# A change to a kernel

A Trainium2 kernel in raw Bass. Each change is traced through the code before it is run; then its result is given, and at the end why.

## The inputs

From the reference program:

~~~python
kernel_name = 'mk_pixart_seq_d4_seqx_r8_6cc8f3'
~~~

The reference program's inputs, by name, type and shape:

~~~text
x: float32 [32, 100, 128]
cond_1024: float32 [32, 128]
ctx_1024: float32 [32, 1444, 128]
L0_xcond_W_mod: float32 [128, 768]
L0_xcond_b_mod: float32 [768]
L0_xcond_W_qkv: float32 [128, 384]
L0_xcond_b_qkv: float32 [384]
L0_xcond_W_proj: float32 [128, 128]
L0_xcond_b_proj: float32 [128]
L0_xcond_W_qc: float32 [128, 128]
L0_xcond_b_qc: float32 [128]
L0_xcond_W_kvc: float32 [128, 256]
L0_xcond_b_kvc: float32 [256]
L0_xcond_W_cproj: float32 [128, 128]
L0_xcond_b_cproj: float32 [128]
L0_xcond_W_mlp1: float32 [128, 512]
L0_xcond_b_mlp1: float32 [512]
L0_xcond_W_mlp2: float32 [512, 128]
L0_xcond_b_mlp2: float32 [128]
L1_xcond_ln1_g: float32 [128]
L1_xcond_ln1_b: float32 [128]
L1_xcond_aff1_w: float32 [128, 256]
L1_xcond_aff1_b: float32 [256]
L1_xcond_ln2_g: float32 [128]
L1_xcond_ln2_b: float32 [128]
L1_xcond_aff2_w: float32 [128, 256]
L1_xcond_aff2_b: float32 [256]
L1_xcond_sa_qw: float32 [128, 128]
L1_xcond_sa_qb: float32 [128]
L1_xcond_sa_kw: float32 [128, 128]
L1_xcond_sa_kb: float32 [128]
L1_xcond_sa_vw: float32 [128, 128]
L1_xcond_sa_vb: float32 [128]
L1_xcond_sa_ow: float32 [128, 128]
L1_xcond_sa_ob: float32 [128]
L1_xcond_ca_qw: float32 [128, 128]
L1_xcond_ca_qb: float32 [128]
L1_xcond_ca_kw: float32 [128, 128]
L1_xcond_ca_kb: float32 [128]
L1_xcond_ca_vw: float32 [128, 128]
L1_xcond_ca_vb: float32 [128]
L1_xcond_ca_ow: float32 [128, 128]
L1_xcond_ca_ob: float32 [128]
L1_xcond_ffn_w1: float32 [128, 512]
L1_xcond_ffn_b1: float32 [512]
L1_xcond_ffn_w2: float32 [512, 128]
L1_xcond_ffn_b2: float32 [128]
L2_xcond_ln_gamma: float32 [128]
L2_xcond_ln_beta: float32 [128]
L2_xcond_Wq: float32 [128, 128]
L2_xcond_Wk: float32 [128, 128]
L2_xcond_Wv: float32 [128, 128]
L2_xcond_router_W: float32 [384, 3]
L2_xcond_router_b: float32 [3]
L2_xcond_e_w1: float32 [3, 384, 256]
L2_xcond_e_b1: float32 [3, 256]
L2_xcond_e_w2: float32 [3, 256, 128]
L2_xcond_e_b2: float32 [3, 128]
L2_xcond_gate_w1: float32 [384, 128]
L2_xcond_gate_b1: float32 [128]
L2_xcond_gate_w2: float32 [128, 128]
L2_xcond_gate_b2: float32 [128]
L2_xcond_out_w: float32 [128, 128]
L2_xcond_out_b: float32 [128]
L3_xcond_adaln_w: float32 [128, 768]
L3_xcond_adaln_b: float32 [768]
L3_xcond_qkv_w: float32 [128, 384]
L3_xcond_qkv_b: float32 [384]
L3_xcond_sa_proj_w: float32 [128, 128]
L3_xcond_sa_proj_b: float32 [128]
L3_xcond_q_w: float32 [128, 128]
L3_xcond_q_b: float32 [128]
L3_xcond_kv_w: float32 [128, 256]
L3_xcond_kv_b: float32 [256]
L3_xcond_ca_proj_w: float32 [128, 128]
L3_xcond_ca_proj_b: float32 [128]
L3_xcond_fc1_w: float32 [128, 512]
L3_xcond_fc1_b: float32 [512]
L3_xcond_fc2_w: float32 [512, 128]
L3_xcond_fc2_b: float32 [128]
~~~

## The kernel

This version passes the check below. Parts that the changes do not touch are left out, as marked.

~~~python
import concourse.bass as bass
from concourse import mybir
from contextlib import ExitStack
F32 = mybir.dt.float32
BF16 = mybir.dt.bfloat16
ACT = mybir.ActivationFunctionType
ALU = mybir.AluOpType
AX = mybir.AxisListType
P = 128
B = 32
N = 100
S = 1444
T = B * N
HEADS = 16
HD = P // HEADS
CH = 4 * N
NCH = T // CH
BANK = 512
KTS = [min(128, S - k) for k in range(0, S, 128)]
PAIRS = HEADS // 2
Q_PARTS = (0, 0, 1, 1, 0, 2)
K_PARTS = (0, 1, 0, 1, 2, 0)
SLOTS = len(Q_PARTS)
SROWS = 16 * SLOTS
MROWS = 6
ROWS = SROWS + MROWS
VW = HD + 1
SCALE = float(HD) ** -0.5
LAG = 3
class Ctx:
    pass
def wait(eng, sem, value):
    if isinstance(value, int) and value <= 0:
        return
    eng.wait_ge(sem, value)
class Batch:
    def __init__(self, i, off, lag):
        self.i, self.off, self.lag = i, off, lag
        self.b, self.s, self.r = i * lag + off, off % lag, i + off // lag
    def prev(self):
        return Batch(self.i, self.off - 1, self.lag)
def tok(buf, c, n=CH):
    return buf[:, bass.ds(c * n, n)]
# ... lines 44 to 51 left out
        for k, (w, src) in enumerate(zip(weights, sources)):
# ... lines 53 to 117 left out
def setup_phase(g, x, cond):
    nc = g.nc
    with ExitStack() as st:
        sem = Sems(g, st)
        xin = st.enter_context(nc.sbuf_tensor("xin", [N, B, P], F32))
        cin = st.enter_context(nc.sbuf_tensor("cin", [B, P], F32))
        loaded, cleared, diag, consts = sem("x_loaded"), sem("cleared"), sem("diagonal"), sem("constants")
        turned, copied, cturned, ctanh, ccopied = sem("x_turned"), sem("x_copied"), sem("cond_turned"), sem("cond_tanh"), sem("cond_copied")
        PER = 4
        with nc.Block() as block:
            @block.sync
            def _(sp):
                sp.dma_start(xin[:, :, :], x.rearrange("b n p -> n b p")).then_inc(loaded, 16)
                sp.dma_start(cin[:, :], cond).then_inc(loaded, 16)
            @block.gpsimd
            def _(pool):
                nc.gpsimd.memset(g.ident[:, :], 0.0).then_inc(cleared, 1)
                pool.wait_ge(cleared, 1)
                nc.gpsimd.affine_select(out=g.ident[:, :], in_=g.ident[:, :], compare_op=ALU.not_equal, fill=1.0,
                                        base=0, pattern=[[-1, P]], channel_multiplier=1).then_inc(diag, 1)
                nc.gpsimd.memset(g.meaner[:, :], 1.0 / P).then_inc(consts, 1)
                nc.gpsimd.memset(g.zero[:, :], 0.0).then_inc(consts, 1)
                nc.gpsimd.memset(g.eps6[:, :], 1e-6).then_inc(consts, 1)
            @block.tensor
            def _(pe):
                pe.wait_ge(diag, 1)
                pe.wait_ge(loaded, 32)
                nc.tensor.transpose(g.ps[:, 7 * BANK:7 * BANK + B], cin[:, :], g.ident[0:B, 0:B]).then_inc(cturned, 1)
                pe.wait_ge(ccopied, 1)
                for b in range(B):
                    at = (b // PER) * BANK + (b % PER) * N
                    nc.tensor.transpose(g.ps[:, at:at + N], xin[:, b, :], g.ident[0:N, 0:N]).then_inc(turned, 1)
            @block.vector
            def _(dve):
                dve.wait_ge(cturned, 1)
                nc.vector.tensor_copy(g.condT[:, :], g.ps[:, 7 * BANK:7 * BANK + B]).then_inc(ccopied, 1)
                dve.wait_ge(ctanh, 1)
                nc.vector.tensor_scalar(g.csilu[:, :], g.csilu[:, :], 0.5, 0.5, ALU.mult, ALU.add).then_inc(ccopied, 1)
                dve.wait_ge(ccopied, 2)
                nc.vector.tensor_tensor(g.csilu[:, :], g.csilu[:, :], g.condT[:, :], ALU.mult).then_inc(ccopied, 1)
                with dve.Fori(0, NCH) as c:
                    dve.wait_ge(turned, PER * (c + 1))
                    nc.vector.tensor_copy(tok(g.xT, c), bank(g, c)).then_inc(copied, 1)
            @block.scalar
# ... lines 162 to 172 stand in the diff
                for dst, src in loads:
                    sp.dma_start(dst, src, allow_slow_non_contiguous=True).then_inc(loaded, 16)
                sp.wait_ge(loaded, 16 * len(loads))
            @block.tensor
            def _(pe):
# ... lines 178 to 185 stand in the diff
                    nc.vector.tensor_scalar(out, g.ps[:, i * BANK:i * BANK + B], bias, 1.0 if one else 0.0,
                                            ALU.add, ALU.add).then_inc(ready, 1)
def l1_mod_phase(g, pairs):
    nc = g.nc
    with ExitStack() as st:
        sem = Sems(g, st)
        done = sem("mod_folded")
        with nc.Block() as block:
            @block.vector
            def _(dve):
                n = 0
                for gamma, beta, ln_g, ln_b in pairs:
                    nc.vector.scalar_tensor_tensor(out=beta, in0=gamma, scalar=ln_b, in1=beta,
                                                   op0=ALU.mult, op1=ALU.add).then_inc(done, 1)
                    n += 1
                    dve.wait_ge(done, n)
                    nc.vector.tensor_scalar(gamma, gamma, ln_g, None, ALU.mult).then_inc(done, 1)
                    n += 1
def project_phase(g, src, xn, eps, mod, projections, residual=None, norm=True, attn=None):
    nc = g.nc
    with ExitStack() as st:
# ... lines 207 to 212 stand in the diff
        mean_full, var_full, var_read = sem("mean_full"), sem("var_full"), sem("var_read")
        normed, modulated = sem("normed"), sem("modulated")
        full = [sem(f"proj_full{i}") for i in range(npart)]
# ... lines 216 to 227 left out
        with nc.Block() as block:
# ... lines 229 to 258 left out
            def _(act):
                if attn:
                    act_attention_close(g, act, attn, A)
                if norm:
                    act_square(g, act, xn, sq, centered, squared)
                    act_std(g, act, sq, var_read, std_ready)
                for i in range(npart):
# ... lines 266 to 271 stand in the diff
            def _(sp):
                for i, (w, bias, dram, scale) in enumerate(projections):
                    sp_parts_out(g, sp, parts[i], dram, low[i], stored[i])
class attention_close_sems:
    def __init__(self, sem):
        self.recip, self.divided, self.o_ready = sem("reciprocal"), sem("divided"), sem("o_ready")
        self.full, self.bank_read, self.gated = sem("out_full"), sem("out_read"), sem("x_gated")
# ... lines 279 to 308 left out
        g.nc.scalar.activation(tok(g.den, c), bank(g, c), ACT.Identity, bias=attn["b"]).then_inc(A.bank_read, 1)
def mlp_phase(g, attn, eps, mod, w1, b1, w2, b2, gelu, gate):
    nc = g.nc
    with ExitStack() as st:
        sem = Sems(g, st)
        xn = st.enter_context(nc.sbuf_tensor(f"xn{g.serial}", [P, T], F32))
# ... lines 315 to 324 left out
        with nc.Block() as block:
# ... lines 326 to 355 left out
            def _(act):
# ... lines 357 to 359 left out
                for m in range(4):
                    with act.Fori(0, NCH) as c:
                        act.wait_ge(h_full[m], c + 1)
                        if m == 0:
                            act.wait_ge(modulated, B)
                        nc.scalar.activation(tok(hidden[m], c), bank(g, c), gelu,
                                             bias=b1[:, m:m + 1]).then_inc(h_ready[m], 1)
                if gate is not None:
# ... lines 368 to 373 stand in the diff
    nk = sum(kts)
# ... lines 375 to 377 left out
    MT = HEADS * 3 if cross else HEADS // 4
    S1 = 9 if cross else 1
    ST_BANK, O_BANK, M_BANK, S1_BANK = 0, 4 * BANK, 5 * BANK, 7 * BANK
    PREP_AT = [1] if not cross else [3, 4, 5, 6, 7, 8, 10, 12, 14] if ln_eps else [0, 1, 2, 3, 4, 5, 8, 11, 14]
    LAST_M, TURN_M, STD_AT = H2 - 8, H2 - 8, H2 - 3
    with ExitStack() as st:
        sem = Sems(g, st)
        sb = lambda name, shape, dt=F32: st.enter_context(nc.sbuf_tensor(f"{name}_{g.serial}", shape, dt))
        vals = [sb(f"vals{s}", [P, len(kts), HEADS, VW]) for s in range(LAG)]
        probs = [sb(f"probs{s}", [P, 8 * N]) for s in range(2)]
        spare = sb("spare", [1, 2])
        osb = [sb(f"osb{s}", [P, CH]) for s in range(LAG)]
        maxima = sb("maxima", [N, MT if cross else HEADS])
        rowmax = sb("rowmax", [N, HEADS]) if cross else maxima
        negmax = sb("negmax", [HEADS, N])
        nparts = sb("nparts", [HEADS, 3, N], BF16)
# ... lines 394 to 404 left out
        slots = lambda name: [sem(f"{name}{s}") for s in range(LAG)]
# ... lines 406 to 411 left out
        qst_loaded, neg_loaded = slots("qstack_loaded"), slots("negmax_loaded")
        m_full, m_read, rowmax_ready, neg_steps = sem("max_full"), sem("max_read"), sem("rowmax_ready"), sem("negmax_steps")
        st_full, exp_done, pv_done = sem("scores_full"), sem("exp_done"), sem("pv_done")
        o_read, o_moved = sem("o_read"), slots("o_moved")
        ones, zeros, ctx_std = sem("ones"), sem("zeros"), sem("ctx_std")
        set_up = 1 + LAG * (2 if cross else 1)
# ... lines 418 to 458 left out
        def pe_turn_max(k):
            b, s, r = k.b, k.s, k.r
            if cross:
                wait(g.pe, rowmax_ready, b + 1)
            else:
                wait(g.pe, m_read, (MT + 1) * b + MT)
            nc.tensor.transpose(ps[0:HEADS, M_BANK:M_BANK + N], rowmax[:, :], g.ident[0:N, 0:N]).then_inc(m_full, 1)
# ... lines 466 to 496 left out
        def pe_batch(k3, k2=None, k1=None):
# ... lines 498 to 568 left out
        def act_batch(k3, k2=None, k1=None, k0=None):
            for n in range(H2):
                act_exp(k3, n)
                if k0 is not None and ln_eps is not None and n == STD_AT:
                    act_ctx_std(k0)
                if k1 is not None and n in PREP_AT:
                    act_prep(k1, PREP_AT.index(n))
# ... lines 576 to 609 left out
        def dve_negmax(k):
# ... lines 611 to 618 left out
            nc.vector.tensor_copy(nparts[:, 0, :], negmax[:, :]).then_inc(neg_steps, 1)
            wait(dve, neg_steps, 4 * b + 1)
            nc.vector.tensor_tensor(negmax[:, :], negmax[:, :], nparts[:, 0, :], ALU.subtract).then_inc(neg_steps, 1)
            wait(dve, neg_steps, 4 * b + 2)
            nc.vector.tensor_copy(nparts[:, 1, :], negmax[:, :]).then_inc(neg_steps, 1)
            wait(dve, neg_steps, 4 * b + 3)
            nc.vector.tensor_tensor(nparts[:, 2, :], negmax[:, :], nparts[:, 1, :], ALU.subtract).then_inc(neg_steps, 1)
        def dve_out(k):
# ... lines 627 to 633 stand in the diff
                for t in range(MT):
                    dve_max(k2, t)
                if cross:
                    dve_rowmax(k2)
                dve_negmax(k2)
            if k0 is not None and ln_eps is not None:
# ... lines 640 to 645 left out
        def pool_norm(k):
# ... lines 647 to 701 left out
        def sp_negmax(k):
            b, s, r = k.b, k.s, k.r
            sp = g.sp
            wait(sp, neg_steps, 4 * b + 4)
            for e in range(2):
                for part in range(3):
                    at = SROWS + 3 * e + part
                    sp.dma_start(g.qst[s][at:at + 1, :, N * e:N * e + N], nparts[e:HEADS:2, part, :]).then_inc(neg_loaded[s], 16)
        def sp_out(k):
# ... lines 711 to 715 left out
            src = g.oscr[s].rearrange("(c r) (a n) -> a c r n", r=32, n=N)
# ... lines 717 to 720 left out
        def sp_batch(k0, k3, k2, k1):
            if cross and k0 is not None:
                sp_load_ctx(k0)
            if k1 is not None:
                sp_stacks(k1)
            if k2 is not None:
                sp_negmax(k2)
            if k3 is not None:
# ... lines 729 to 734 stand in the diff
                g.pe = pe
                pe.wait_ge(ones, set_up)
                for b in range(2):
                    for t in range(S1):
                        pe_prep(known(b), t)
# ... lines 740 to 750 stand in the diff
                act.wait_ge(ones, set_up)
                for b in range(2):
                    if ln_eps is not None:
                        act_ctx_std(known(b))
                    for t in range(S1):
# ... lines 756 to 765 stand in the diff
                g.dve = dve
                nc.vector.memset(ps[:, O_BANK:O_BANK + CH], 0.0).then_inc(ones, 1)
                for s in range(LAG):
                    if cross:
                        nc.vector.memset(vals[s][:, len(kts) - 1, :, :], 0.0).then_inc(zeros, 1)
                        nc.vector.memset(vals[s][:, 0:len(kts) - 1, :, HD:VW], 1.0).then_inc(ones, 1)
                        dve.wait_ge(zeros, s + 1)
                    nc.vector.memset(vals[s][0:kts[-1], len(kts) - 1, :, HD:VW], 1.0).then_inc(ones, 1)
                if ln_eps is not None:
                    nc.vector.memset(meanvar[:, :, :], 1.0).then_inc(ones, 1)
                    dve.wait_ge(ones, set_up + 1)
                    for b in range(2):
# ... lines 778 to 787 stand in the diff
                g.pool = pool
                for b in range(2):
# ... lines 790 to 800 stand in the diff
            @block.sync
            def _(sp):
                g.sp = sp
                if cross:
# ... lines 805 to 814 stand in the diff
def l2_query_phase(g, nx, u, gamma, beta, eps, wq, wkT):
    nc = g.nc
    with ExitStack() as st:
        sem = Sems(g, st)
        sq = st.enter_context(nc.sbuf_tensor(f"sq{g.serial}", [P, T], F32))
# ... lines 820 to 825 left out
            def _(pe):
                pe_linear(g, pe, [g.meaner[:, :]], [lambda c: tok(g.xT, c)], None, 1, None, mean_full)
                pe_linear(g, pe, [g.meaner[:, :]], [lambda c: tok(sq, c)], squared, 1, centered, var_full)
                pe_linear(g, pe, [wq], [lambda c: tok(nx, c)], affine, 1, var_read, q_full)
                pe_linear(g, pe, [wkT], [lambda c: tok(sq, c)], q_read, 1, q_read, u_full)
            @block.vector
            def _(dve):
                dve_center(g, dve, g.xT, nx, mean_full, centered)
                dve_variance(g, dve, sq, eps, var_full, var_read)
                dve_normalize(g, dve, nx, sq, std_ready, rstd_ready, normed)
                with dve.Fori(0, NCH) as c:
                    dve.wait_ge(normed, c + 1)
                    nc.vector.tensor_scalar(tok(nx, c), tok(nx, c), gamma, beta, ALU.mult, ALU.add).then_inc(affine, 1)
# ... lines 839 to 848 left out
def l2_attention_phase(g, u):
    nc, ps = g.nc, g.ps
    kts = KTS
    full = len(kts) - 1
    T_BANK, P_BANK, E_BANK = 3 * BANK, 5 * BANK, 7 * BANK
    with ExitStack() as st:
        sem = Sems(g, st)
        sb = lambda name, shape, dt=F32: st.enter_context(nc.sbuf_tensor(f"{name}_{g.serial}", shape, dt))
# ... lines 857 to 864 left out
        s_full, mx_done, nmx_done, exp_done, inv_done, p_norm = (sem("scores_full"), sem("max_done"), sem("negmax_done"),
                                                                 sem("exp_done"), sem("inverse_done"), sem("normalized"))
        p_full, p_read, e_full, e_read = sem("pturned_full"), sem("pturned_read"), sem("evidence_full"), sem("evidence_read")
# ... lines 868 to 890 left out
        def pe_evidence(pe, k):
            b, s, r = k.b, k.s, k.r
            wait(pe, p_norm, b + 1)
            for t in range(3):
                wait(pe, p_read, 3 * b + max(t - 1, 0))
                for i, kt in enumerate(range(4 * t, 4 * t + 4)):
                    o = P_BANK + BANK * (t % 2) + N * i
                    n = kts[kt]
                    ins = nc.tensor.transpose(ps[0:n, o:o + N], pq[s][:, 128 * kt:128 * kt + n], g.ident[0:N, 0:N])
# ... lines 900 to 902 left out
            for kt, n in enumerate(kts):
                ins = nc.tensor.matmul(ps[:, E_BANK:E_BANK + N], ctok[s][0:n, kt, :], pT[s][0:n, kt, :],
                                       start=(kt == 0), stop=(kt == full))
            ins.then_inc(e_full, 1)
        def act_scores(act, k):
            b, s, r = k.b, k.s, k.r
            for t in range(3):
# ... lines 910 to 930 stand in the diff
            wait(dve, exp_done, b + 1)
            nc.vector.reciprocal(inv[s][:, :], total[s][:, :]).then_inc(inv_done, 1)
            wait(dve, inv_done, b + 1)
            nc.vector.tensor_scalar(pq[s][:, :], pq[s][:, :], inv[s][:, 0:1], None, ALU.mult).then_inc(p_norm, 1)
        def dve_evidence(dve, k):
# ... lines 936 to 942 stand in the diff
                    ins = nc.vector.tensor_copy(pT[s][:, 4 * t:4 * t + 4, :], src)
                else:
                    nc.vector.tensor_copy(pT[s][:, 4 * t:4 * t + 3, :], src[:, 0:3, :])
                    ins = nc.vector.tensor_copy(pT[s][0:kts[-1], full, :], src[0:kts[-1], 3, :])
                ins.then_inc(p_read, 1)
        def dve_out(dve, k):
            b, s, r = k.b, k.s, k.r
            wait(dve, e_full, b + 1)
# ... lines 951 to 1012 stand in the diff
    with ExitStack() as st:
        sem = Sems(g, st)
        sb = lambda name: st.enter_context(nc.sbuf_tensor(f"{name}_{g.serial}", [P, T], F32))
        probs = [sb(f"router{e}") for e in range(E)]
        top, h0, h1, routed, term = sb("top"), sb("h0"), sb("h1"), sb("routed"), sb("term")
        ev = g.den
# ... lines 1019 to 1026 left out
        y_full, y_read, added = ([sem(f"expert_{n}{e}") for e in range(E)] for n in ("full", "read", "added"))
        g1_full, g1_read, g2_full, g2_read = sem("gate1_full"), sem("gate1_read"), sem("gate2_full"), sem("gate2_read")
        o_full, o_read, x_done = sem("delta_full"), sem("delta_read"), sem("x_done")
# ... lines 1030 to 1119 left out
            def _(pool):
                for e in range(1, E):
                    with pool.Fori(0, NCH) as c:
                        pool.wait_ge(y_read[e], c + 1)
                        nc.gpsimd.tensor_tensor(tok(routed, c), tok(routed, c), tok(term, c), ALU.add).then_inc(added[e], 1)
def output_phase(g, out):
    nc = g.nc
    PER = 4
    with ExitStack() as st:
        sem = Sems(g, st)
# ... lines 1130 to 1133 left out
            def _(pe):
                for b in range(B):
                    nc.tensor.transpose(g.ps[0:N, b * P:b * P + P], g.xT[:, b * N:b * N + N], g.ident[:, :]).then_inc(turned, 1)
            @block.vector
            def _(dve):
                for c in range(NCH):
                    dve.wait_ge(turned, PER * (c + 1))
                    nc.vector.tensor_copy(xout[:, PER * c:PER * c + PER, :],
                                          g.ps[0:N, c * BANK:c * BANK + BANK].rearrange("p (b f) -> p b f", f=P)).then_inc(copied, 1)
            @block.sync
            def _(sp):
                for c in range(NCH):
                    sp.wait_ge(copied, c + 1)
                    sp.dma_start(out[PER * c:PER * c + PER, :, :].rearrange("b n p -> n b p"),
                                 xout[:, PER * c:PER * c + PER, :]).then_inc(stored, 16)
                sp.wait_ge(stored, 16 * NCH)
def weight(w):
    return w.rearrange("(k p) m -> p k m", p=P)
def stack_scope(g, stack):
    nc = g.nc
# ... lines 1154 to 1171 stand in the diff
        g.serial += 1
        sb = lambda name, shape: st.enter_context(nc.sbuf_tensor(f"{name}_{pre}", shape, F32))
        A = lambda n: a[f"{pre}_xcond_{names[n]}"] if isinstance(names[n], str) else names[n]
        stack_scope(g, st)
        loads = []
# ... lines 1177 to 1182 left out
        if l1:
            get = lambda n: a[f"L1_xcond_{n}"]
            qkv = [load(f"w{n}", get(f"sa_{n}w"), [P, P])[:, :] for n in "qkv"]
# ... lines 1186 to 1199 left out
        else:
            get = lambda n: a[f"{pre}_xcond_{names[n]}"]
            wqkv, bqkv = load("wqkv", get("qkv"), [P, 3 * P]), load("bqkv", row(get("bqkv")), [P, 3])
            qkv = [wqkv[:, P * i:P * i + P] for i in range(3)]
# ... lines 1204 to 1211 left out
            w2, b2 = load("w2", weight(get("w2")), [P, 4, P]), load("b2", row(get("b2")), [P, 1])
            bmod = load("bmod", row(get("bmod")), [P, 6])
# ... lines 1214 to 1220 stand in the diff
        cross_close = dict(w=cwo[:, :], b=cbo[:, 0:1], vb=cqkvb[2], gate=None)
# ... lines 1222 to 1228 stand in the diff
        mlp_phase(g, cross_close, eps, (mul2, add2), lambda m: w1[:, P * m:P * m + P], b1, lambda m: w2[:, m, :],
                  b2[:, 0:1], ACT.Gelu if l1 else ACT.Gelu_apprx_tanh, gate2)
def router_layer(g, a):
    nc = g.nc
    get = lambda n: a[f"L2_xcond_{n}"]
    with ExitStack() as st:
        sb = lambda name, shape: st.enter_context(nc.sbuf_tensor(f"{name}_L2", shape, F32))
        loads = []
# ... lines 1237 to 1241 left out
        wq, wk, wv = (load(n, get(n), [P, P]) for n in ("Wq", "Wk", "Wv"))
# ... lines 1243 to 1258 left out
                def _(pe):
                    nc.tensor.transpose(g.ps[:, 0:P], wk[:, :], g.ident[:, :]).then_inc(turned, 1)
                @block.vector
                def _(dve):
                    dve.wait_ge(turned, 1)
                    nc.vector.tensor_copy(wkT[:, :], g.ps[:, 0:P]).then_inc(copied, 1)
# ... lines 1265 to 1267 left out
        l2_experts_phase(g, nx, dict(wv=wv[:, :], router=router, rb=rb, w1=w1[:].rearrange("p (e k) r -> p e k r", e=3),
                                     b1=b1, w2=w2[:].rearrange("p (e k) r -> p e k r", e=3), b2=b2, g1=g1, gb1=gb1[:, 0:1],
                                     g2=g2[:, :], gb2=gb2[:, 0:1], out=ow[:, :], ob=ob[:, 0:1]))
def program(nc, a, out, layers=(0, 1, 2, 3)):
    g = Ctx()
    g.nc, g.serial = nc, 0
    g.ctx = a["ctx_1024"]
# ... lines 1275 to 1280 stand in the diff
        g.ps = st.enter_context(nc.psum_tensor("ps", [P, 8 * BANK], F32))
        g.xT, g.oT, g.den = sb("xT", [P, T]), sb("oT", [P, T]), sb("den", [P, T])
        g.ident, g.meaner = sb("ident", [P, P]), sb("meaner", [P, P])
        g.eps6, g.zero = sb("eps6", [P, 1]), sb("zero", [P, 1])
        g.condT, g.csilu = sb("condT", [P, B]), sb("csilu", [P, B])
# ... lines 1286 to 1314 left out
~~~

## The check

Each version is built for the chip and then run in the instruction-level simulator with its race detector on. The run must end, and the outputs must be finite and agree with the reference within bounds. A version can fail by a data race, a semaphore race, a deadlock, NaN or inf, wrong values, a read of memory that it has not written, or a refusal by the build. The simulator fills memory that was never written with NaN and refuses most reads of bytes that still belong to an earlier tile.

## Change 1, to the kernel above

~~~diff
--- before.py
+++ after.py
@@ -162,11 +162,11 @@
             def _(act):
                 act.wait_ge(ccopied, 1)
                 nc.scalar.activation(g.csilu[:, :], g.condT[:, :], ACT.Tanh, scale=0.5).then_inc(ctanh, 1)
-def load_phase(g, loads, mods):
+def load_phase(g, loads, mods, clear_stacks=False):
     nc = g.nc
     with ExitStack() as st:
         sem = Sems(g, st)
-        loaded, full, ready = sem("weights_loaded"), sem("mod_full"), sem("mod_ready")
+        loaded, full, ready, stacks_set = sem("weights_loaded"), sem("mod_full"), sem("mod_ready"), sem("stacks_set")
         with nc.Block() as block:
             @block.sync
             def _(sp):
@@ -178,8 +178,17 @@
                 pe.wait_ge(loaded, 16 * len(loads))
                 for i, (out, w, src, bias, one) in enumerate(mods):
                     nc.tensor.matmul(g.ps[:, i * BANK:i * BANK + B], w, src, start=True, stop=True).then_inc(full, 1)
+            @block.gpsimd
+            def _(pool):
+                if clear_stacks:
+                    for s in range(LAG):
+                        nc.gpsimd.memset(g.qst[s][:, :, :], 0.0).then_inc(stacks_set, 1)
+                    nc.gpsimd.memset(g.kst[1][:, :, 0:2 * CH], 0.0).then_inc(stacks_set, 1)
             @block.vector
             def _(dve):
+                if clear_stacks:
+                    nc.vector.memset(g.kst[0][SROWS:ROWS, :, 0:LAG * CH], 1.0).then_inc(stacks_set, 1)
+                    nc.vector.memset(g.kst[2][:, :, 0:2 * CH], 0.0).then_inc(stacks_set, 1)
                 dve.wait_ge(loaded, 16 * len(loads))
                 for i, (out, w, src, bias, one) in enumerate(mods):
                     dve.wait_ge(full, i + 1)
@@ -207,6 +216,7 @@
         sem = Sems(g, st)
         sq = st.enter_context(nc.sbuf_tensor(f"sq{g.serial}", [P, T], F32))
         npart = len(projections)
+        stacks_set = sem("stacks_set")
         parts = [st.enter_context(nc.sbuf_tensor(f"parts{g.serial}_{i}", [P, 3, T], BF16)) for i in range(npart)]
         A = attention_close_sems(sem) if attn else None
         centered, squared, std_ready, rstd_ready = sem("centered"), sem("squared"), sem("std_ready"), sem("rstd_ready")
@@ -266,6 +276,10 @@
                     act_split(g, act, sq, parts[i], f_ready[i], high[i], rest[i], middle[i])
             @block.gpsimd
             def _(pool):
+                if attn:
+                    for s in range(LAG):
+                        nc.gpsimd.memset(g.kst[s][SROWS:ROWS, :, :], 1.0).then_inc(stacks_set, 1)
+                    pool.wait_ge(stacks_set, LAG)
                 for i in range(npart):
                     pool_split(g, pool, sq, parts[i], high[i], rest[i], middle[i], low[i])
             @block.sync
@@ -368,6 +382,263 @@
                     with act.Fori(0, NCH) as c:
                         act.wait_ge(y_full, c + 1)
                         nc.scalar.activation(tok(xn, c), bank(g, c), ACT.Identity, bias=b2).then_inc(y_read, 1)
+def self_attention_phase(g, wv, xn):
+    nc, ps = g.nc, g.ps
+    GB, G = CH // N, NCH
+    H = 2 * GB
+    MT = GB * HEADS // 4
+    LAST_M, TURN_M = 5, 5
+    LD = 16 * SLOTS
+    ST_BANK, O_BANKS, M_BANK = 0, (4 * BANK, 7 * BANK), 5 * BANK
+    V_BANK = M_BANK + BANK
+    with ExitStack() as st:
+        sem = Sems(g, st)
+        sb = lambda name, shape, dt=F32: st.enter_context(nc.sbuf_tensor(f"{name}_{g.serial}", shape, dt))
+        qextra = sb("qextra", [ROWS, PAIRS, 2 * CH], BF16)
+        queries = [g.kst[1], g.kst[2], qextra]
+        keys = g.kst[0]
+        vals = [sb(f"vals{s}", [N, GB, HEADS, VW]) for s in range(LAG)]
+        xb = [sb(f"xb{s}", [P, CH]) for s in range(LAG)]
+        probs = [sb(f"probs{s}", [P, 8 * N]) for s in range(2)]
+        osb = [sb(f"osb{s}", [P, HEADS // 4, GB, N]) for s in range(LAG)]
+        maxima = sb("maxima", [N, GB, HEADS])
+        negmax = sb("negmax", [HEADS, CH])
+        nparts = sb("nparts", [HEADS, 3, CH], BF16)
+        slots = lambda name: [sem(f"{name}{s}") for s in range(LAG)]
+        set_up, cleared, tokens_ready = sem("set_up"), sem("extra_stack_cleared"), sem("tokens_ready")
+        v_full, v_read = sem("values_full"), sem("values_read")
+        q_loaded, k_loaded, neg_loaded, o_moved = slots("q_loaded"), slots("k_loaded"), slots("negmax_loaded"), slots("o_moved")
+        m_full, m_read, neg_steps = sem("max_full"), sem("max_read"), sem("negmax_steps")
+        st_full, exp_done, pv_done, o_read = sem("scores_full"), sem("exp_done"), sem("pv_done"), sem("o_read")
+        SET_UP = len(O_BANKS) + LAG
+        tiles_by = lambda n: min(MT, -(-MT * (n + 1) // LAST_M))
+        def pe_tokens_values(k):
+            wait(g.pe, tokens_ready, k.b + 1)
+            wait(g.pe, m_read, (MT + 1) * k.b + MT)
+            for bb in range(GB):
+                ins = nc.tensor.matmul(ps[0:N, V_BANK + P * bb:V_BANK + P * bb + P], xb[k.s][:, N * bb:N * bb + N],
+                                       wv, start=True, stop=True)
+            ins.then_inc(v_full, 1)
+        def pe_max(k, t):
+            b, s, r = k.b, k.s, k.r
+            if t == 0:
+                wait(g.pe, k_loaded[s], LD * (r + 1))
+                wait(g.pe, q_loaded[s], 2 * LD * (r + 1))
+            wait(g.pe, m_read, (MT + 1) * b + max(t - 1, 0))
+            if t == 1:
+                wait(g.pe, v_read, b)
+            bb = t // 4
+            for i in range(4):
+                h = 4 * (t % 4) + i
+                o = M_BANK + BANK * (t % 2) + N * i
+                q0, k0 = CH * (h % 2) + N * bb, CH * s + N * bb
+                ins = nc.tensor.matmul(ps[0:N, o:o + N], queries[s][0:SROWS, h // 2, q0:q0 + N],
+                                       keys[0:SROWS, h // 2, k0:k0 + N], start=True, stop=True)
+            ins.then_inc(m_full, 1)
+        def pe_turn_max(k):
+            wait(g.pe, m_read, (MT + 1) * k.b + MT)
+            for bb in range(GB):
+                ins = nc.tensor.transpose(ps[0:HEADS, M_BANK + N * bb:M_BANK + N * bb + N], maxima[:, bb, :], g.ident[0:N, 0:N])
+            ins.then_inc(m_full, 1)
+        def pe_scores(k, n):
+            b, s, r = k.b, k.s, k.r
+            bb, hf = n // 2, n % 2
+            if n == 0:
+                wait(g.pe, neg_loaded[s], 16 * MROWS * (r + 1))
+            else:
+                wait(g.pe, exp_done, H * b + n - 1)
+            k0 = CH * s + N * bb
+            for jj in range(4):
+                o = ST_BANK + (2 * hf + jj // 2) * BANK + 2 * N * (jj % 2)
+                both = queries[s][0:ROWS, 4 * hf + jj, 0:2 * CH].rearrange("p (e n) -> p e n", e=2)[:, :, N * bb:N * bb + N]
+                ins = nc.tensor.matmul(ps[0:N, o:o + 2 * N].rearrange("p (e n) -> p e n", e=2),
+                                       keys[0:ROWS, 4 * hf + jj, k0:k0 + N], both, start=True, stop=True)
+            ins.then_inc(st_full, 1)
+        def pe_values(k, n):
+            b, s, r = k.b, k.s, k.r
+            bb, hf = n // 2, n % 2
+            if hf == 0:
+                wait(g.pe, o_read, GB * b + bb - 1)
+            if n == 0:
+                wait(g.pe, v_read, b + 1)
+            wait(g.pe, exp_done, H * b + n + 1)
+            for i in range(8):
+                h = 8 * hf + i
+                q = 32 * (h % 4)
+                o = O_BANKS[bb % 2] + N * (h // 4)
+                ins = nc.tensor.matmul(ps[q:q + VW, o:o + N], vals[s][:, bb, h, :], probs[hf][0:N, N * i:N * i + N],
+                                       start=(hf == 0 and i < 4), stop=True, skip_group_check=True)
+            ins.then_inc(pv_done, 1)
+        def pe_group(k3, k2=None):
+            done = 0
+            for n in range(H):
+                pe_scores(k3, n)
+                if k2 is not None:
+                    for t in range(done, tiles_by(n)):
+                        pe_max(k2, t)
+                    done = tiles_by(n)
+                if n:
+                    pe_values(k3, n - 1)
+                if k2 is not None and n == TURN_M:
+                    pe_turn_max(k2)
+                    pe_tokens_values(k2)
+            pe_values(k3, H - 1)
+        def act_values(k):
+            wait(g.act, v_full, k.b + 1)
+            nc.scalar.activation(vals[k.s][:, :, :, 0:HD],
+                                 ps[0:N, V_BANK:V_BANK + GB * P].rearrange("p (b h d) -> p b h d", b=GB, h=HEADS),
+                                 ACT.Copy).then_inc(v_read, 1)
+        def act_group(k3, k2=None):
+            for n in range(H):
+                hf = n % 2
+                wait(g.act, st_full, H * k3.b + n + 1)
+                wait(g.act, pv_done, H * k3.b + max(n - 1, 0))
+                src = ps[0:N, (2 * hf) * BANK:(2 * hf + 2) * BANK].rearrange("p (k n) -> p k n", k=2)[:, :, 0:CH]
+                nc.scalar.activation(probs[hf][0:N, :].rearrange("p (k n) -> p k n", k=2), src, ACT.Exp).then_inc(exp_done, 1)
+                if k2 is not None and n == TURN_M + 1:
+                    act_values(k2)
+        def dve_max(k, t):
+            wait(g.dve, m_full, (MT + 1) * k.b + t + 1)
+            at, c = M_BANK + BANK * (t % 2), 4 * (t % 4)
+            nc.vector.tensor_reduce(maxima[:, t // 4, c:c + 4], ps[0:N, at:at + CH].rearrange("p (h k) -> p h k", h=4),
+                                    AX.X, ALU.max).then_inc(m_read, 1)
+        def dve_negmax(k):
+            b, dve = k.b, g.dve
+            wait(dve, m_full, (MT + 1) * (b + 1))
+            wait(dve, neg_steps, 4 * b)
+            nc.vector.tensor_scalar(negmax[:, :], ps[0:HEADS, M_BANK:M_BANK + CH], -1.0, None, ALU.mult).then_inc(m_read, 1)
+            wait(dve, m_read, (MT + 1) * (b + 1))
+            p = k.prev()
+            wait(dve, neg_loaded[p.s], 16 * MROWS * (p.r + 1))
+            nc.vector.tensor_copy(nparts[:, 0, :], negmax[:, :]).then_inc(neg_steps, 1)
+            wait(dve, neg_steps, 4 * b + 1)
+            nc.vector.tensor_tensor(negmax[:, :], negmax[:, :], nparts[:, 0, :], ALU.subtract).then_inc(neg_steps, 1)
+            wait(dve, neg_steps, 4 * b + 2)
+            nc.vector.tensor_copy(nparts[:, 1, :], negmax[:, :]).then_inc(neg_steps, 1)
+            wait(dve, neg_steps, 4 * b + 3)
+            nc.vector.tensor_tensor(nparts[:, 2, :], negmax[:, :], nparts[:, 1, :], ALU.subtract).then_inc(neg_steps, 1)
+        def dve_out(k, bb):
+            wait(g.dve, pv_done, H * k.b + 2 * bb + 2)
+            o = O_BANKS[bb % 2]
+            nc.vector.tensor_copy(osb[k.s][:, :, bb, :], ps[:, o:o + CH].rearrange("p (a n) -> p a n", n=N)).then_inc(o_read, 1)
+        def dve_group(k3, k2=None):
+            if k3 is None:
+                for t in range(MT):
+                    dve_max(k2, t)
+                dve_negmax(k2)
+                return
+            done = 0
+            for n in range(H):
+                if k2 is not None:
+                    for t in range(done, tiles_by(n)):
+                        dve_max(k2, t)
+                    done = tiles_by(n)
+                if n % 2 == 0 and n:
+                    dve_out(k3, n // 2 - 1)
+                if k2 is not None and n == TURN_M:
+                    dve_negmax(k2)
+            dve_out(k3, GB - 1)
+        def pool_tokens(k):
+            wait(g.pool, v_full, k.b - LAG + 1)
+            nc.gpsimd.tensor_tensor(xb[k.s][:, :], tok(xn, k.b), g.zero[:, 0:1].to_broadcast([P, CH]), ALU.add).then_inc(tokens_ready, 1)
+        def sp_stacks(k):
+            b, s, r, sp = k.b, k.s, k.r, g.sp
+            wait(sp, st_full, H * (b - LAG + 1))
+            for slot, part in enumerate(Q_PARTS):
+                for e in range(2):
+                    src = g.qscr[:, part, bass.ds(b * CH, CH)].rearrange("(j q) n -> q j n", q=16)[8 * e:8 * e + 8]
+                    at = 16 * slot + 8 * e
+                    sp.dma_start(queries[s][at:at + 8, :, CH * e:CH * e + CH], src).then_inc(q_loaded[s], 16)
+            for slot, part in enumerate(K_PARTS):
+                src = g.kall[:, part, bass.ds(b * CH, CH)].rearrange("(j q) n -> q j n", q=16)
+                sp.dma_start(keys[16 * slot:16 * slot + 16, :, CH * s:CH * s + CH], src).then_inc(k_loaded[s], 16)
+        def sp_negmax(k):
+            s, sp = k.s, g.sp
+            wait(sp, neg_steps, 4 * k.b + 4)
+            for e in range(2):
+                for part in range(3):
+                    at = SROWS + 3 * e + part
+                    sp.dma_start(queries[s][at:at + 1, :, CH * e:CH * e + CH], nparts[e:HEADS:2, part, :]).then_inc(neg_loaded[s], 16)
+        def sp_out(k):
+            b, s, r, sp = k.b, k.s, k.r, g.sp
+            wait(sp, o_read, GB * (b + 1))
+            sp.dma_start(g.oself[s], osb[s][:, :, :, :].rearrange("p a b n -> p (a b n)")).then_inc(o_moved[s], 16)
+            wait(sp, o_moved[s], 144 * r + 16)
+            src = g.oself[s].rearrange("(c r) (a n) -> a c r n", r=32, n=CH)
+            for a in range(4):
+                sp.dma_start(g.oT[32 * a:32 * a + 32, bass.ds(b * CH, CH)], src[a, :, 0:HD, :]).then_inc(o_moved[s], 16)
+                sp.dma_start(g.den[32 * a:32 * a + 32, bass.ds(b * CH, CH)],
+                             src[a, :, HD:HD + 1, :].to_broadcast([4, HD, CH])).then_inc(o_moved[s], 16)
+        def sp_group(k3, k2, k1):
+            if k1 is not None:
+                sp_stacks(k1)
+            if k2 is not None:
+                sp_negmax(k2)
+            sp_out(k3)
+        at = lambda i, off: Batch(i, off, LAG)
+        known = lambda b: Batch(0, b, LAG) if b < G else None
+        loops = (G - 2) // LAG
+        with nc.Block() as block:
+            @block.tensor
+            def _(pe):
+                g.pe = pe
+                pe.wait_ge(set_up, SET_UP)
+                for t in range(MT):
+                    pe_max(known(0), t)
+                pe_turn_max(known(0))
+                pe_tokens_values(known(0))
+                pe_group(known(0), known(1))
+                with pe.Fori(0, loops) as i:
+                    for u in range(1, LAG + 1):
+                        pe_group(at(i, u), at(i, u + 1))
+                pe_group(known(G - 1))
+            @block.scalar
+            def _(act):
+                g.act = act
+                act.wait_ge(set_up, SET_UP)
+                act_values(known(0))
+                act_group(known(0), known(1))
+                with act.Fori(0, loops) as i:
+                    for u in range(1, LAG + 1):
+                        act_group(at(i, u), at(i, u + 1))
+                act_group(known(G - 1))
+            @block.vector
+            def _(dve):
+                g.dve = dve
+                nc.vector.memset(qextra[:, :, :], 0.0).then_inc(cleared, 1)
+                for o in O_BANKS:
+                    nc.vector.memset(ps[:, o:o + CH], 0.0).then_inc(set_up, 1)
+                for s in range(LAG):
+                    nc.vector.memset(vals[s][:, :, :, HD:VW], 1.0).then_inc(set_up, 1)
+                dve_group(None, known(0))
+                dve_group(known(0), known(1))
+                with dve.Fori(0, loops) as i:
+                    for u in range(1, LAG + 1):
+                        dve_group(at(i, u), at(i, u + 1))
+                dve_group(known(G - 1))
+            @block.gpsimd
+            def _(pool):
+                g.pool = pool
+                for b in range(LAG):
+                    pool_tokens(known(b))
+                for b in range(LAG, G):
+                    pool_tokens(known(b))
+            @block.sync
+            def _(sp):
+                g.sp = sp
+                sp_stacks(known(0))
+                sp_stacks(known(1))
+                sp_negmax(known(0))
+                sp.wait_ge(cleared, 1)
+                for b in range(G):
+                    if b == 1:
+                        with sp.Fori(0, loops - 1) as i:
+                            for u in range(1, LAG + 1):
+                                sp_group(at(i, u), at(i, u + 1), at(i, u + 2))
+                    if not 1 <= b <= LAG * (loops - 1):
+                        sp_group(known(b), known(b + 1), known(b + 2))
+                for s in range(LAG):
+                    sp.wait_ge(o_moved[s], 144 * len(range(s, G, LAG)))
 def attention_phase(g, cross, wk=None, kb=None, wv=None, ln_eps=None, xn=None):
     nc, ps = g.nc, g.ps
     kts = KTS if cross else [N]
@@ -627,7 +898,6 @@
             b, s, r = k.b, k.s, k.r
             dve = g.dve
             wait(dve, pv_done, H2 * (b + 1))
-            wait(dve, o_moved[s], 144 * r)
             nc.vector.tensor_copy(osb[s][:, :], ps[:, O_BANK:O_BANK + CH]).then_inc(o_read, 1)
         def dve_batch(k3, k2=None, k0=None):
             if k2 is not None:
@@ -729,6 +999,7 @@
                 sp_out(k3)
         at = lambda i, off: Batch(i, off, LAG)
         known = lambda b: Batch(0, b, LAG) if 0 <= b < B else None
+        loops = (B - 2) // LAG - 1
         with nc.Block() as block:
             @block.tensor
             def _(pe):
@@ -740,11 +1011,12 @@
                 for t in range(MT):
                     pe_max(known(0), t)
                 pe_turn_max(known(0))
-                with pe.Fori(0, (B - 2) // LAG) as i:
-                    for u in range(LAG):
+                pe_batch(known(0), known(1), known(2))
+                with pe.Fori(0, loops) as i:
+                    for u in range(1, LAG + 1):
                         pe_batch(at(i, u), at(i, u + 1), at(i, u + 2))
-                pe_batch(known(B - 2), known(B - 1))
-                pe_batch(known(B - 1))
+                for b in range(LAG * loops + 1, B):
+                    pe_batch(known(b), known(b + 1), known(b + 2))
             @block.scalar
             def _(act):
                 g.act = act
@@ -756,10 +1028,11 @@
                         act_prep(known(b), t)
                 if ln_eps is not None:
                     act_ctx_std(known(2))
-                with act.Fori(0, (B - 2) // LAG - 1) as i:
-                    for u in range(LAG):
+                act_batch(known(0), known(1), known(2), known(3))
+                with act.Fori(0, loops) as i:
+                    for u in range(1, LAG + 1):
                         act_batch(at(i, u), at(i, u + 1), at(i, u + 2), at(i, u + 3))
-                for b in range(B - 2 - LAG, B):
+                for b in range(LAG * loops + 1, B):
                     act_batch(known(b), known(b + 1), known(b + 2), known(b + 3))
             @block.vector
             def _(dve):
@@ -778,10 +1051,11 @@
                         dve_stats(known(b))
                         dve_ctx_rstd(known(b))
                 dve_batch(None, known(0), known(2))
-                with dve.Fori(0, (B - 2) // LAG - 1) as i:
-                    for u in range(LAG):
+                dve_batch(known(0), known(1), known(3))
+                with dve.Fori(0, loops) as i:
+                    for u in range(1, LAG + 1):
                         dve_batch(at(i, u), at(i, u + 1), at(i, u + 3))
-                for b in range(B - 2 - LAG, B):
+                for b in range(LAG * loops + 1, B):
                     dve_batch(known(b), known(b + 1), known(b + 3))
             @block.gpsimd
             def _(pool):
@@ -790,11 +1064,13 @@
                     pool_norm(known(b))
                     pool_split_keys(known(b))
                 pool_norm(known(2))
-                with pool.Fori(0, (B - 2) // LAG - 1) as i:
-                    for u in range(LAG):
+                pool_split_keys(known(2))
+                pool_norm(known(3))
+                with pool.Fori(0, loops) as i:
+                    for u in range(1, LAG + 1):
                         pool_split_keys(at(i, u + 2))
                         pool_norm(at(i, u + 3))
-                for b in range(B - LAG, B):
+                for b in range(LAG * loops + 3, B):
                     pool_split_keys(known(b))
                     if b + 1 < B:
                         pool_norm(known(b + 1))
@@ -805,10 +1081,11 @@
                     sp_load_ctx(known(0))
                 sp_batch(known(1), None, None, known(0))
                 sp_batch(known(2), None, known(0), known(1))
-                with sp.Fori(0, (B - 2) // LAG - 1) as i:
-                    for u in range(LAG):
+                sp_batch(known(3), known(0), known(1), known(2))
+                with sp.Fori(0, loops) as i:
+                    for u in range(1, LAG + 1):
                         sp_batch(at(i, u + 3), at(i, u), at(i, u + 1), at(i, u + 2))
-                for b in range(B - 2 - LAG, B):
+                for b in range(LAG * loops + 1, B):
                     sp_batch(known(b + 3), known(b), known(b + 1), known(b + 2))
                 for s in range(LAG):
                     sp.wait_ge(o_moved[s], 144 * len(range(s, B, LAG)))
@@ -910,21 +1187,19 @@
                 wait(act, t_full, 3 * b + t + 1)
                 a = BANK * t
                 w = min(BANK, S - a)
-                if t == 0 and not (isinstance(b, int) and b < 1):
+                if t == 0:
                     wait(act, s_full, b)
                 nc.scalar.activation(ctxT[s][:, a:a + w], ps[:, T_BANK + BANK * (t % 2):T_BANK + BANK * (t % 2) + w],
                                      ACT.Copy).then_inc(t_read, 1)
             wait(act, nmx_done, b + 1)
-            if not (isinstance(b, int) and b < 2):
-                wait(act, p_full, 3 * (b - 1))
+            wait(act, p_full, 3 * (b - 1))
             nc.scalar.activation(pq[s][:, :], ps[0:N, 0:S], ACT.Exp, bias=nmx[s][:, :], accum_out=total[s][:, :]).then_inc(exp_done, 1)
         def dve_scores(dve, k):
             b, s, r = k.b, k.s, k.r
             wait(dve, s_full, b + 1)
             nc.vector.reduce_max(mx[s][:, :], ps[0:N, 0:S], AX.X).then_inc(mx_done, 1)
             wait(dve, mx_done, b + 1)
-            if not (isinstance(b, int) and b < 2):
-                wait(dve, exp_done, b - 1)
+            wait(dve, exp_done, b - 1)
             nc.vector.tensor_scalar(nmx[s][:, :], mx[s][:, :], -1.0, None, ALU.mult).then_inc(nmx_done, 1)
         def dve_normalize_weights(dve, k):
             b, s, r = k.b, k.s, k.r
@@ -936,7 +1211,7 @@
             b, s, r = k.b, k.s, k.r
             for t in range(3):
                 wait(dve, p_full, 3 * b + t + 1)
-                if t == 0 and not (isinstance(b, int) and b < 1):
+                if t == 0:
                     wait(dve, e_full, b)
                 src = ps[:, P_BANK + BANK * (t % 2):P_BANK + BANK * (t % 2) + CH].rearrange("p (k n) -> p k n", n=N)
                 if t < 2:
@@ -951,62 +1226,70 @@
             nc.vector.tensor_copy(g.oT[:, bass.ds(b * N, N)], ps[:, E_BANK:E_BANK + N]).then_inc(e_read, 1)
         def pool_query(pool, k):
             b, s, r = k.b, k.s, k.r
-            if not (isinstance(b, int) and b < 2):
-                wait(pool, s_full, b - 1)
+            wait(pool, s_full, b - 1)
             nc.gpsimd.tensor_tensor(ub[s][:, :], u[:, bass.ds(b * N, N)], g.zero[:, 0:1].to_broadcast([P, N]), ALU.add).then_inc(u_ready, 1)
         at = lambda i, off: Batch(i, off, LAG)
         known = lambda b: Batch(0, b, LAG)
-        loops = (B - 2) // LAG
+        loops = (B - 2) // LAG - 1
         with nc.Block() as block:
             @block.sync
             def _(sp):
                 for b in range(LAG):
                     sp_load(sp, known(b))
-                with sp.Fori(0, loops - 1) as i:
+                with sp.Fori(0, loops) as i:
                     for u in range(LAG):
                         sp_load(sp, at(i, u + LAG))
-                for b in range(LAG * loops, B):
+                for b in range(LAG * (loops + 1), B):
                     sp_load(sp, known(b))
             @block.gpsimd
             def _(pool):
                 pool_query(pool, known(0))
                 pool_query(pool, known(1))
-                with pool.Fori(0, loops) as i:
+                with pool.Fori(0, loops + 1) as i:
                     for u in range(LAG):
                         pool_query(pool, at(i, u + 2))
             @block.tensor
             def _(pe):
                 pe_scores(pe, known(0))
                 pe_scores(pe, known(1))
+                pe_evidence(pe, known(0))
+                pe_scores(pe, known(2))
                 with pe.Fori(0, loops) as i:
-                    for u in range(LAG):
+                    for u in range(1, LAG + 1):
                         pe_evidence(pe, at(i, u))
                         pe_scores(pe, at(i, u + 2))
-                pe_evidence(pe, known(B - 2))
-                pe_evidence(pe, known(B - 1))
+                for b in range(LAG * loops + 1, B):
+                    pe_evidence(pe, known(b))
+                    if b + 2 < B:
+                        pe_scores(pe, known(b + 2))
             @block.scalar
             def _(act):
                 act_scores(act, known(0))
                 act_scores(act, known(1))
+                act_scores(act, known(2))
                 with act.Fori(0, loops) as i:
-                    for u in range(LAG):
+                    for u in range(1, LAG + 1):
                         act_scores(act, at(i, u + 2))
+                for b in range(LAG * loops + 3, B):
+                    act_scores(act, known(b))
             @block.vector
             def _(dve):
+                def dve_batch(k, k1, k2):
+                    dve_evidence(dve, k)
+                    if k1 is not None:
+                        dve_normalize_weights(dve, k1)
+                    dve_out(dve, k)
+                    if k2 is not None:
+                        dve_scores(dve, k2)
                 dve_scores(dve, known(0))
                 dve_normalize_weights(dve, known(0))
                 dve_scores(dve, known(1))
+                dve_batch(known(0), known(1), known(2))
                 with dve.Fori(0, loops) as i:
-                    for u in range(LAG):
-                        dve_evidence(dve, at(i, u))
-                        dve_normalize_weights(dve, at(i, u + 1))
-                        dve_out(dve, at(i, u))
-                        dve_scores(dve, at(i, u + 2))
-                for b in (B - 2, B - 1):
-                    dve_evidence(dve, known(b))
-                    if b == B - 2:
-                        dve_normalize_weights(dve, known(B - 1))
-                    dve_out(dve, known(b))
+                    for u in range(1, LAG + 1):
+                        dve_batch(at(i, u), at(i, u + 1), at(i, u + 2))
+                for b in range(LAG * loops + 1, B):
+                    dve_batch(known(b), known(b + 1) if b + 1 < B else None, known(b + 2) if b + 2 < B else None)
 def l2_experts_phase(g, nx, w):
     nc = g.nc
     E = 3
@@ -1154,18 +1437,6 @@
     g.serial += 1
     g.kst = [stack.enter_context(nc.sbuf_tensor(f"kst{s}_{g.serial}", [ROWS, PAIRS, S], BF16)) for s in range(LAG)]
     g.qst = [stack.enter_context(nc.sbuf_tensor(f"qst{s}_{g.serial}", [ROWS, PAIRS, 2 * N], BF16)) for s in range(LAG)]
-    with ExitStack() as st:
-        sem = Sems(g, st)
-        done = sem("stacks_set")
-        with nc.Block() as block:
-            @block.gpsimd
-            def _(pool):
-                for s in range(LAG):
-                    nc.gpsimd.memset(g.qst[s][:, :, :], 0.0).then_inc(done, 1)
-            @block.vector
-            def _(dve):
-                for s in range(LAG):
-                    nc.vector.memset(g.kst[s][SROWS:ROWS, :, :], 1.0).then_inc(done, 1)
 def transformer_layer(g, a, pre, names, eps, silu_mod, l1):
     nc = g.nc
     with ExitStack() as st:
@@ -1214,7 +1485,7 @@
             wm = load("wm", get("wmod"), [P, 6 * P])
             mods = [(mod[:, k, :], wm[:, P * k:P * k + P], g.csilu[:, :], bmod[:, k:k + 1], k in (1, 4)) for k in range(6)]
             add1, mul1, gate1, add2, mul2, gate2 = (mod[:, k, :] for k in range(6))
-        load_phase(g, loads, mods)
+        load_phase(g, loads, mods, clear_stacks=True)
         if l1:
             l1_mod_phase(g, [(mul1, add1, ln[0][0][:, 0:1], ln[0][1][:, 0:1]), (mul2, add2, ln[1][0][:, 0:1], ln[1][1][:, 0:1])])
         self_close = dict(w=wo[:, :], b=bo[:, 0:1], vb=qkvb[2], gate=gate1)
@@ -1222,7 +1493,7 @@
         with nc.sbuf_tensor(f"xn_{pre}", [P, T], F32) as xn:
             project_phase(g, g.xT, xn, eps, (mul1, add1),
                           [(qkv[0], qkvb[0], g.qscr, SCALE), (qkv[1], qkvb[1], g.kall, 1.0)])
-            attention_phase(g, False, wv=qkv[2], xn=xn)
+            self_attention_phase(g, qkv[2], xn)
         with nc.sbuf_tensor(f"xn2_{pre}", [P, T], F32) as xn:
             project_phase(g, g.xT, xn, eps, None, [(cqkv[0], cqkvb[0], g.qscr, SCALE)], norm=not l1, attn=self_close)
         attention_phase(g, True, wk=cqkv[1], kb=cqkvb[1], wv=cqkv[2], ln_eps=eps if pre == "L0" else None)
@@ -1275,6 +1546,7 @@
     g.qscr = nc.dram_tensor("q_parts", (P, 3, T), BF16).ap()
     g.kall = nc.dram_tensor("k_parts", (P, 3, T), BF16).ap()
     g.kscr = [nc.dram_tensor(f"ctx_k_parts{s}", (P, 3, S), BF16).ap() for s in range(LAG)]
+    g.oself = [nc.dram_tensor(f"o_self_sums{s}", (P, 4 * CH), F32).ap() for s in range(LAG)]
     g.oscr = [nc.dram_tensor(f"o_sums{s}", (P, CH), F32).ap() for s in range(LAG)]
     with ExitStack() as st:
         sb = lambda name, shape: st.enter_context(nc.sbuf_tensor(name, shape, F32))
~~~

### Trace

1. The diff in order.
 - `load_phase` gains `clear_stacks`: Pool zeroes `g.qst[s]` and `kst[1]` columns 0:800. Vector sets `kst[0]` rows 96:102, columns 0:1200, to 1.0 and zeroes `kst[2]` columns 0:800.
 - `project_phase` with `attn`: Pool sets rows 96:102 of all `kst` to 1.0.
 - New `self_attention_phase`: GB=4, G=8, H=8, MT=16, PSUM banks 0-3 scores, 4 and 7 outputs, 5 and 6 maxima, 6 values, DRAM `g.oself`.
 - `attention_phase`: `wait(dve, o_moved[s], 144 * r)` goes, and the first batch is peeled on each engine.
 - Router attention: guards dropped, first batch peeled.
 - `stack_scope` loses its block, and `g.oself` is allocated.

2. Who sets the stack bytes now? The self phase reads `keys` rows 96:102 only up to column 3*400=1200, which is set. Queries need zeros in the opposite head half. `kst[1]`, `kst[2]` and `qextra` get them over all 102 rows. `qextra` is cleared before `sp.wait_ge(cleared, 1)`, and the first stack into it is `sp_stacks(known(2))`, issued later. The cross phase needs `kst` rows 96:102 at 1.0, and the memsets under `if attn:` restore them after the queries dirtied them. The only project call between self attention and cross attention passes `attn=self_close`. These bytes are covered.

3. Space. Self phase: qextra 12800, vals 3*2304, xb 3*1600, probs 6400, osb 3*6400, maxima 256, negmax 1600, nparts 2400, in all 54368 bytes. The preceding project phase holds at least sq 12800 plus two parts of 19200, 51200, beside the same `xn`. Growth is about 3 KB. Residents are near 131 KB, and the printed weights leave several KB under 208 KiB. The full load list is left out.

4. Counts. Queries: 12 DMAs, 192 = 2*LD. Keys: 6, 96 = LD. Negmax: 6, 96 = 16*MROWS. Set-up: 2 + 3 = 5 = SET_UP. `m_full` and `m_read` each rise 16+1 per group, and `neg_steps` rises 4. Output: 16 + 8*16 = 144. All agree.

5. Trips. loops=2: PE runs groups 0, then 1..6, then 7. SP runs 0, one trip over 1,2,3, then 4..7, with `known(8)` None. Pool's tokens run 0..7.

6. Banks 5 and 6. `pe_max` t=0 waits 17b, so the negated maxima have been read. t=1 waits `v_read` b, so ACT has left bank 6. `pe_tokens_values` waits 17b+16, after the last odd tile is read. Bank 6 holds exactly 4*128=512 columns. No conflict here.

7. Output banks. Writes for bb wait `o_read` 4b+bb-1. For b=1, bb=0 that is 3, so group 0's bb=2 has left bank 4. `start` is true only for i<4 with hf=0, one per quadrant. The later columns find their bits clear and overwrite, as the Trainium skill's PSUM page describes for disjoint columns sharing a bank. The memset covers the unwritten rows that `dve_out` reads.

8. Could PE and Vector deadlock? `tiles_by` gives 4,7,10,13,16. PE at n=3, t=12 waits for tile 10's read, which Vector does after `dve_out(0)`, needing `pv_done` 8b+2. PE issued values(1) at n=2. At n=5 the turn needs all 16 reads, and Vector's `dve_out(1)` needs values(3), issued at n=4. ACT reads values at n=6, after PE's n=5. Vector's `neg_loaded` of the previous group comes from SP work that needs only earlier groups. The chain advances.

9. Score layout. Probability column 200*jj+100*e+n gives i=2jj+e, head 8hf+i, matching `h = 8 * hf + i`. Output a=h//4, c=h%4 lands at row 32a+8c. Values agree.

10. Stack reuse. `sp_stacks(b)` waits `st_full` 8(b-2), so all scores of b-3 are finished. `vals[s]` is rewritten at n=6 of group b-1, whose earlier waits reach `pv_done` past group b-3. `xb` waits `v_full` b-2. Each reuse is ordered.

11. The removed wait guarded `osb[s]`. Is that still ordered? SP in `sp_out(b-3)` waits 144r+16, so the DMA reading `osb` has landed. Negmax(b) is issued later, PE waits for it, and Vector waits on `pv_done`. So `osb` is safe in the self phase. The cross `sp_out` lines are left out.

12. The DRAM scratch is another matter. In the new `sp_out`, group 0 writes `g.oself[0]`, waits `o_moved[0]` 16, then starts eight DMAs that read `g.oself[0]`, raising the count to 144. Group 3 has s=0, r=1. Its lines are `wait(sp, o_read, GB * (b + 1))`, then `sp.dma_start(g.oself[s], ...)`, and only afterwards `wait(sp, o_moved[s], 144 * r + 16)`, that is 160. Does anything before that write wait for 144?

13. Candidates: `o_read` comes from Vector, which in `dve_out` waits only `pv_done`. PE waits on loads, exponentials and reads, never on `o_moved`. SP's waits in groups 1 and 2 on this semaphore family are `o_moved[1]` and `o_moved[2]`. The final waits come after all groups. Nothing orders group 0's eight reads before group 3's write.

14. Does the shared SP queue order them? The Trainium skill's DMA page says that, within one queue of one engine, an earlier descriptor has finished reading when a later one completes, but that nothing orders DMAs across the 16 engines. The write is split over 128 partitions, while the reads have outer dimensions 4 (source) and 32 (destination). The same bytes can fall to different engines, so the queue closes nothing in general.

15. Cross phase: the deleted wait used to put the previous readers before `o_read`, and thereby before a scratch write. The lines that write `g.oscr` are left out, so only the self phase is certain.

16. Peeled loops. Cross: 0, 1..27, 28..31 on PE; Pool splits 2, 3..29, 30, 31 and normalizes through 31. Router: evidence 0..31, scores 0..31, queries 2..31 over ten trips. The dropped guards had values at or below zero, which `wait` skips. No trip is lost.

17. Weighing. Counts, layout, banks and liveness hold. One fault remains: from group 3 the write to `g.oself[0]` is unordered against group 0's reads. It would be met as a data race in DRAM. In time the reads are three groups old, so values would probably stay right; the remaining doubt is whether the detector accepts same-queue DMAs as ordered. The forecast is a data race.

Verdict before the run: it fails with a data race (chance of passing: 42 in 100).

### Result

The version passed the check.

## Why change 1 passed

A near version failed with a data race:

~~~text
RaceCondition: Serialization hazard (Pool instruction with Q7 core 0 writing SBUF partitions 96-111 then Pool instruction with Q7 core 6 writing SBUF partitions 96-111): the earlier instruction is Pool instruction #65 and engine Pool is only synchronized with Pool instructions through #62 when the current instruction issues; two Q7 cores both reading, or both writing, the same 16 SBUF partitions at the same time can corrupt data and hang the Pool engine (seen on trn2 hardware). Make the Pool engine wait for the earlier instruction's completion before it issues the current one.
Earlier instruction:
[cut]
~~~

From that version to this one:

~~~diff
--- before.py
+++ after.py
@@ -280,4 +280,5 @@
                     for s in range(LAG):
                         nc.gpsimd.memset(g.kst[s][SROWS:ROWS, :, :], 1.0).then_inc(stacks_set, 1)
+                    pool.wait_ge(stacks_set, LAG)
                 for i in range(npart):
                     pool_split(g, pool, sq, parts[i], high[i], rest[i], middle[i], low[i])
~~~

The fragile place is the Pool block of `project_phase`. With `attn` set, three memsets write `g.kst[s][SROWS:ROWS, :, :]`, which is rows 96 to 101. In Pool compute instructions the cores are counted from the operand's start partition, so core 0 serves partitions 96-111 here. Next on the same queue comes `pool_split` over the projection's 128-partition buffers, where core 6 serves 96-111. Program order does not hold one core back for another, as the Trainium skill says of consecutive Pool instructions. The buffers need not share a byte.

`pool.wait_ge(stacks_set, LAG)` closes this: three memsets raise the semaphore by one each, so Pool passes at 3, after all have completed.

The near version lacks only that line. Its message names core 0 writing 96-111, then core 6 writing 96-111, with Pool synchronized only through #62 and #65 as the earlier instruction. Likely #65 is the last memset and the current one the first write of `pool_split`, whose body is left out. The core-overlap rule comes from the message.

The suspected `g.oself[0]` reuse also holds. Group 1's write follows group 0's reads on SP's queue, and `wait(sp, o_moved[s], 144 * r + 16)` waits for it with r=0. Which rule the checker applied there is not shown.

On a chip. No chip run of this version is shown, and a pass in the simulator leaves that open.

The trace in hindsight. Step 2 met the `if attn:` memsets and closed on "These bytes are covered". It asked only who writes the bytes, and never set the start partition 96 beside the next Pool instruction. The added wait showed that an order was needed there.

Step 13 is false: "Nothing orders group 0's eight reads before group 3's write." It dismissed SP's waits in groups 1 and 2 because they use other semaphores. Step 14 stated the rule but tried it only on group 0's reads against group 3's write, not on the writes that SP had waited for in between. When a later descriptor completes, earlier ones on that engine and queue have finished reading. Group 1's write to `g.oself[1]` has 128 partitions on both sides, so by the Trainium skill's DMA page it uses all 16 engines. SP waits for its full 16 before reaching group 3, so group 0's earlier reads are over on every engine. Step 15's "only the self phase is certain" falls with them, and step 17 therefore ranked a fault that the passing version does not have. The slot arithmetic of steps 3 to 10 recounts correctly.

To carry over. For DRAM scratch reused on one DMA queue, check whether a later 16-engine DMA already waited for proves the earlier reads finished.
